# A change to a kernel

A Trainium2 kernel in raw Bass. Each change is traced through the code before it is run; then its result is given, and at the end why.

## The inputs

From the reference program:

~~~python
kernel_name = 'mk_seq_preln_d1_jaxref_r8_7f64cf'
_drawn_inputs = setup_inputs
def setup_inputs(seed: int=0):
    np.random.seed(seed)
    _w = jnp.asarray
    def _L0_attn_setup():
        import jax, jax.numpy as jnp
        import numpy as np
        B, S, D, H = (2, 256, 256, 16)
        HD = D // H
        def _alibi_slopes(num_heads):
            ratio = 2.0 ** (-8.0 / num_heads)
            return ratio ** jnp.arange(1, num_heads + 1, dtype=jnp.float32)
        key = jax.random.key(seed)
        ks = jax.random.split(key, 9)
        sd = 1.0 / np.sqrt(D)
        inp = {'x': jax.random.normal(ks[0], (B, S, D), dtype=jnp.float32)}
        for i, name in enumerate(['Wq', 'Wk', 'Wv', 'Wo']):
            inp[name] = jax.random.normal(ks[1 + i], (D, D), dtype=jnp.float32) * sd
        for i, name in enumerate(['bq', 'bk', 'bv', 'bo']):
            inp[name] = jax.random.normal(ks[5 + i], (D,), dtype=jnp.float32) * 0.02
        return inp
    _L0_attn_in = _L0_attn_setup()
    def _L0_ffn_setup():
        import jax, jax.numpy as jnp
        import numpy as np
        EPS = 1e-08
        def _quantize(w):
            gamma = jnp.mean(jnp.abs(w))
            return jnp.clip(jnp.round(w / (gamma + EPS)), -1.0, 1.0)
        def _bitlinear(x, w):
            return jnp.matmul(x, _quantize(w).T)
        key = jax.random.key(seed)
        k1, k2, k3, k4 = jax.random.split(key, 4)
        d, h = (256, 704)
        x = jax.random.normal(k1, (4, 256, d), dtype=jnp.float32)
        w1 = jax.random.normal(k2, (h, d), dtype=jnp.float32)
        w2 = jax.random.normal(k3, (h, d), dtype=jnp.float32)
        w3 = jax.random.normal(k4, (d, h), dtype=jnp.float32)
        return {'x': x, 'w1': w1, 'w2': w2, 'w3': w3}
    _L0_ffn_in = _L0_ffn_setup()
    _d = {'L0_attn_x': _L0_attn_in['x'], 'L0_attn_Wq': _L0_attn_in['Wq'], 'L0_attn_bq': _L0_attn_in['bq'], 'L0_attn_Wk': _L0_attn_in['Wk'], 'L0_attn_bk': _L0_attn_in['bk'], 'L0_attn_Wv': _L0_attn_in['Wv'], 'L0_attn_bv': _L0_attn_in['bv'], 'L0_attn_Wo': _L0_attn_in['Wo'], 'L0_attn_bo': _L0_attn_in['bo'], 'L0_ffn_w1': _L0_ffn_in['w1'], 'L0_ffn_w2': _L0_ffn_in['w2'], 'L0_ffn_w3': _L0_ffn_in['w3']}
    _x0 = _d['L0_attn_x']
    _d['L0_attn_x'] = jax.random.normal(jax.random.fold_in(jax.random.key(seed), 1), (1, 2048, 256), dtype=_x0.dtype)
    del _x0
    return _d
def setup_inputs(seed=0):
    import zlib
    import numpy as np
    out = dict(_drawn_inputs(seed))
    spreads = {}
    factors = {'L0_attn_bq': 6.572, 'L0_attn_bk': 8.0}
    for name, (base, spread) in spreads.items():
        noise = np.random.default_rng([zlib.crc32(name.encode()), seed]).standard_normal(out[name].shape)
        drawn = base * np.exp(spread * noise) if base else spread * noise
        out[name] = jnp.asarray(drawn.astype(out[name].dtype))
    for name, factor in factors.items():
        out[name] = (out[name] * factor).astype(out[name].dtype)
    return out
~~~

## The kernel

This version passes the check below. Parts that the changes do not touch are left out, as marked.

~~~python
import concourse.bass as bass
from concourse import mybir
from contextlib import ExitStack
def preln_layer(nc, x, Wq, bq, Wk, bk, Wv, bv, Wo, bo, w1, w2, w3, alibi, out):
    F32, F32R, BF16 = mybir.dt.float32, mybir.dt.float32r, mybir.dt.bfloat16
    ALU = mybir.AluOpType
    ACT = mybir.ActivationFunctionType
    AX = mybir.AxisListType
    _, T, D = x.shape
    FH = w1.shape[0]
    H = 16
    HD = D // H
    P = 128
    CH = 512
    NCH = T // CH
    TPC = CH // P
    G = 4
    NHG = H // G
    KT = D // P
    GM = NHG // KT
    FT = (FH + P - 1) // P
    FROWS = [min(P, FH - i * P) for i in range(FT)]
    HALF = CH // 2
    EPS = 1e-5
    QEPS = 1e-8
# ... lines 26 to 32 left out
    KSLOTS, QSLOTS, PSLOTS, KPOOL = 7, 3, 11, 5
    SBANKS, RING, SIDE_AFTER = 3, 4, 1
# ... lines 35 to 37 left out
    n_steps = [TPC * (c + 1) for c, _ in units]
    first_step = [sum(n_steps[:u]) for u in range(NU + 1)]
    NS = first_step[NU]
    phase0 = [first_step[c * NHG] for c in range(NCH)] + [NS]
    steps = [(u, j) for u in range(NU) for j in range(n_steps[u])]
# ... lines 43 to 50 left out
    def swap_step(u):
        v = u - 1
        return first_step[u] - (3 if n_steps[v] > TPC else 2)
# ... lines 54 to 58 left out
    def pre_groups(c):
        return ([("xT", c, k) for k in range(KT)] + [(w, c, m) for m in range(KT) for w in "kq"]
                + [("v", c, i) for i in range(TPC // 2)])
    weight_groups = [("w", i, k) for i in range(3) for k in range(2)]
    def post_groups(c):
        up = [[("up", c, h, m) for m in range(FT)] for h in range(2)]
# ... lines 65 to 85 stand in the diff
    def turn_weight(u, k):
        i, h, t = turn_of(u, k)
        return 0.16 + 0.44 * (1 if i < units[u][0] else (t + 1) / TPC)
    def vector_room(s):
        c, ph = units[steps[s][0]][0], s - phase0[units[steps[s][0]][0]]
        cost = SIDE_COST.get(side[s] and side[s][0], (0, 0))
# ... lines 92 to 94 left out
        if s in TERN_STEPS:
            room -= 1.5
        if c >= 1 and ph == POST_AT[c] + 3 or ph in (LN_AT[c], LN_AT[c] + 2):
            room -= 1.3
        if c >= 1 and ph == 5:
# ... lines 100 to 102 left out
    step_swap = [None] * NS
    for u in range(1, NU):
# ... lines 105 to 107 left out
        s, done = a, 0.0
        for k in range(n_turns(u)):
            while (done + weight[k] / 2) / sum(weight) > sum(room[:s - a + 1]) / sum(room):
                s += 1
# ... lines 112 to 123 stand in the diff
    tail_groups = [("ctxT",), late[0], ("ctxB",), late[1], *post[0:2], late[2], *post[2:]]
    order = head_groups + [g for g in side if g] + tail_groups
    number = {g: i for i, g in enumerate(order)}
    READS_LAST = {"gamma": "v", "ctxT": "v", "ctxB": "a", "xT": "a", "k": "a", "q": "a", "v": "v", "w": "a", "wo": "v",
                  "x2T": "v", "up": "v", "down": "v"}
    def reads_last(g):
        return "v" if g in head_splits else READS_LAST[g[0]]
    NHEAD, NTAIL0 = len(head_groups), len(order) - len(tail_groups)
    in_s_bank, prev_user, emptied = [], [], []
    last = {}
    for i, g in enumerate(order):
        b = (i if i < NHEAD else i - NTAIL0 if i >= NTAIL0 else 0) % (1 + SBANKS)
        in_s_bank.append(b)
        prev_user.append(last.get(b) if b else None)
        last[b] = i
        e = reads_last(g)
        emptied.append((e, 1 + sum(reads_last(q) == e for q in order[:i])))
    def ring_groups(groups):
        return [("side", *g) for g in groups if in_s_bank[number[g]] == 0]
# ... lines 143 to 156 stand in the diff
    for use in ring_use:
        turns_to.append(turns_to[-1] + (use[0] == "turn"))
        ready_to.append(ready_to[-1] + (use[0] != "side"))
    splits = [g for g in order if g[0] in "kq"]
    split_no = {g: i for i, g in enumerate(splits)}
    halves = [g for g in order if g[0] in ("x2T", "up")]
    half_no = {g: i for i, g in enumerate(halves)}
    ups = [g for g in order if g[0] == "up"]
    up_no = {g: i for i, g in enumerate(ups)}
    parts = nc.dram_tensor("parts", (2, NCH, NHG, HD, 2, G, CH), F32, kind="Internal").ap()
    alibi_parts = nc.dram_tensor("alibi_parts", (2, H, T), F32, kind="Internal").ap()
    rden_dram = nc.dram_tensor("rden_dram", (NCH, H, CH), F32, kind="Internal").ap()
    ctx_dram = nc.dram_tensor("ctx_dram", (NCH, NHG, G, 32, CH), F32, kind="Internal").ap()
    es = ExitStack()
    with es:
# ... lines 172 to 176 left out
        qst = sb("qst", [P, QSLOTS, G, CH], F32R)
        probs = sb("probs", [P, PSLOTS, CH])
        vals = sb("vals", [P, T // P, H, VW])
        xin = sb("xin", [P, TPC, D])
        xnT = sb("xnT", [P, KT, CH])
        wq_s, wk_s, wv_s, wo_s = (sb(n, [P, KT, D]) for n in ("wq_s", "wk_s", "wv_s", "wo_s"))
        w1T, w2T = sb("w1T", [P, KT, FH], F32R), sb("w2T", [P, KT, FH], F32R)
        w3T = sb("w3T", [P, FT, D], F32R)
# ... lines 185 to 192 left out
        xn2 = work[:, 1024:2048].rearrange("p (t n) -> p t n", t=TPC)
        x1 = work[:, 2048:3072].rearrange("p (t n) -> p t n", t=TPC)
# ... lines 195 to 211 left out
        x2T = sb("x2T", [P, 2, KT, HALF], F32R)
# ... lines 213 to 222 left out
        st = sb("st", [P, TPC, 6])
        mv = sb("mv", [P, TPC, 2])
# ... lines 225 to 227 left out
        rstd = sb("rstd", [P, TPC])
# ... lines 229 to 243 left out
        def hT_of(g):
            return hT_last if g[1:3] == (NCH - 1, 1) else hT[:, :, :, :]
# ... lines 246 to 250 left out
        x_in = sem("x_in")
# ... lines 252 to 272 left out
        rstd_ok = sem("rstd_ok")
        xn0_ok = sem("xn0_ok")
        xn_ok = sem("xn_ok")
        xn2_ok = sem("xn2_ok")
# ... lines 277 to 279 left out
        side_ready = sem("side_ready")
# ... lines 281 to 287 left out
        q_in = [sem(f"q_in{i}") for i in range(QSLOTS)]
# ... lines 289 to 306 left out
        lo_ok = sem("lo_ok")
# ... lines 308 to 313 left out
        def need_ring_bank(eng, x):
# ... lines 315 to 317 left out
            elif i >= 0 and ring_use[i][0] == "swap":
                eng.wait_ge(mT_ok, ring_use[i][1] + 1)
# ... lines 320 to 332 left out
        def need_side(eng, g):
            eng.wait_ge(side_ready, number[g] + 1)
        def need_empty(eng, g):
            e, n = emptied[number[g]]
            eng.wait_ge(side_a if e == "a" else side_v, n)
        @block.sync
        def _(sp):
            def load_x(c):
                if c >= 1:
                    need_side(sp, ("xT", c - 1, KT - 1))
                sp.dma_start(xin[:, :, :], x[0, c * CH:(c + 1) * CH, :].rearrange("(t p) d -> p t d", p=P))\
                    .then_inc(x_in, 16)
            def load_x1(c):
# ... lines 346 to 351 left out
                sp.dma_start(x1_of(c), x[0, c * CH:(c + 1) * CH, :].rearrange("(t p) d -> p t d", p=P))\
                    .then_inc(x1_in if c < NCH - 1 else xlast_in, 16)
            def store_parts(g):
                i = split_no[g]
                w = 0 if g[0] == "q" else 1
                need_split(sp, g)
                for part in range(2):
                    sp.dma_start(parts[w, g[1], g[2] * GM:(g[2] + 1) * GM, :, part, :, :], hi_lo(i)[:, part, :])\
                        .then_inc(parts_out[i % 2], 16)
# ... lines 361 to 365 left out
            def load_k(n):
                v, i = pieces[n]
                parts_there("k", i, units[v][1])
                if n >= KSLOTS:
                    pu, pi = pieces[n - KSLOTS]
                    sp.wait_ge(scores_ready, G * (first_step[pu] + TPC * pi + TPC))
                if n < KPOOL:
                    sp.wait_ge(k_rows, n + 1)
                elif n < KSLOTS:
                    sp.wait_ge(k_rows_v, n - KPOOL + 1)
                hg = units[v][1]
                src = part_rows(1, i, hg).rearrange("d p h n -> (d p) (h n)")
                for b in range(2):
                    sp.dma_start(kst[b * P // 2:b * P // 2 + R_HALF, n % KSLOTS, :, :].bitcast(F32), src)\
                        .then_inc(k_in[n % KSLOTS], 16)
                alibi_rows(n)
            def load_q(v):
                c, hg = units[v]
                parts_there("q", c, hg)
                if v >= QSLOTS:
                    sp.wait_ge(scores_ready, G * first_step[v - QSLOTS + 1])
                if v < QSLOTS:
                    sp.wait_ge(q_rows, v + 1)
                for a in range(2):
                    src = part_rows(0, c, hg)[:, a:a + 1, :, :].rearrange("d a h n -> d a (h n)")
                    sp.dma_start(qst[a * P // 2:a * P // 2 + R_HALF, v % QSLOTS, :, :].bitcast(F32),
                                 src.to_broadcast([HD, 2, G * CH])).then_inc(q_in[v % QSLOTS], 16)
            def first_half(g, part):
# ... lines 394 to 398 left out
                src = hi_lo(i)[0:G * HD, part, :]
                for b in range(2):
                    row = b * P // 2 + part if g[0] == "k" else part * P // 2 + b
                    end = row // (P // 2) * (P // 2) + R_HALF
                    if g[0] == "k":
                        sp.dma_start(kst[row:end:2, 0, :, :].bitcast(F32), src).then_inc(k_in[0], 16)
                    else:
                        sp.dma_start(qst[row:end:2, 0, :, :].bitcast(F32), src).then_inc(q_in[0], 16)
# ... lines 407 to 423 left out
            def load_ctx(c):
                sp.wait_ge(ctx_out, 16 * (NHG * (c + 1) - (c == NCH - 1)))
# ... lines 426 to 434 left out
            def spread_rden(c):
# ... lines 436 to 442 left out
                for m in range(KT):
                    r, h0 = ctx_rows(c, m), m * P // HD
                    rows = rden_dram[c, h0:h0 + r // HD, :].rearrange("h (a n) -> h a n", a=1)
                    sp.dma_start(den_c[0:r, m, :], rows.to_broadcast([r // HD, HD, CH])).then_inc(ctx_in, 16)
            def store_out(c, h):
                need_empty(sp, ("down", c, h))
                t0 = c * CH + h * HALF
                sp.dma_start(out[0, t0:t0 + HALF, :].rearrange("(t p) d -> p t d", p=P), fin)\
                    .then_inc(out_done, 16)
            def load_raw(i, w):
# ... lines 453 to 455 left out
                sp.dma_start(w_rows[i][0:FH - full, FT - 1, :], w[full:FH, :]).then_inc(raw_in[i], 16)
            load_x(0)
            for dst, src in ((w_raw[0], Wk), (w_raw[1], Wq)):
                sp.dma_start(dst, src.rearrange("(k p) n -> p k n", p=P)).then_inc(wqk_in, 16)
            sp.dma_start(al[:, 0, :], alibi).then_inc(al_in, 16)
            sp.dma_start(wv_s[:, :, :], Wv.rearrange("(k p) n -> p k n", p=P)).then_inc(w_in, 16)
            sp.dma_start(bv_b[:, :], bv.rearrange("(a n) -> a n", a=1).to_broadcast([P, D])).then_inc(w_in, 16)
            sp.wait_ge(pad_ok, 1)
            load_raw(0, w1)
            for dst, src in ((bias_k, bk), (bq_raw, bq)):
                for hg in range(NHG):
                    p0 = hg % GM * G * HD
                    sp.dma_start(dst[p0:p0 + G * HD, hg // GM:hg // GM + 1],
                                 src[hg * G * HD:(hg + 1) * G * HD].rearrange("(h d o) -> d h o", d=HD, o=1),
# ... lines 470 to 472 left out
            for part in range(2):
                sp.dma_start(alibi_parts[part, :, :].rearrange("h (i n) -> (h i) n", n=H * T // P),
                             al[:, 1 + part, :]).then_inc(al_out, 16)
# ... lines 476 to 482 left out
            first_half(("q", 0, 0), 1)
            store_parts(("k", 0, 0))
            store_parts(("q", 0, 0))
            load_k(1)
# ... lines 487 to 501 stand in the diff
            for n in range(3, len(pieces)):
                v, i = pieces[n]
                c = units[v][0]
# ... lines 505 to 511 left out
            for v in range(3, NU):
                c = units[v][0]
                s = max(0, first_step[max(0, v - QSLOTS + 1)] - 1)
# ... lines 515 to 517 left out
            for s, (u, j) in enumerate(steps):
                c, hg = units[u]
                ph = s - phase0[c]
                g = side[s - 1] if s else None
                if g and g[0] in "kq":
                    store_parts(g)
                if g and g[0] == "down":
                    store_out(g[1], g[2])
                for v in q_at.get(s, []):
                    load_q(v)
                for n in k_at.get(s, []):
                    load_k(n)
# ... lines 530 to 549 left out
            sp.wait_ge(out_done, 16 * 2 * NCH)
        @block.gpsimd
        def _(pool):
            chain = [0]
            def link(ins):
                chain[0] += 1
                ins.then_inc(pself, 1)
                pool.wait_ge(pself, chain[0])
# ... lines 558 to 566 left out
            for i in range(2):
                ins = nc.gpsimd.memset(w_rows[i][FROWS[FT - 1]:P, FT - 1, :], 0.0)
            ins.then_inc(pad_ok, 1)
            pool.wait_ge(pad_ok, 1)
            link(nc.gpsimd.memset(ident[:, :], 0.0))
            ins = nc.gpsimd.affine_select(out=ident[:, :], in_=ident[:, :], compare_op=ALU.not_equal, fill=1.0,
                                          base=0, pattern=[[-1, P]], channel_multiplier=1)
            ins.then_inc(ident_ok, 1)
            pool.wait_ge(ident_ok, 1)
            def power(n, t0=0, t1=TPC):
                pool.wait_ge(var_ok, n)
                nc.gpsimd.tensor_tensor(rstd[:, t0:t1], ve[:, t0:t1], mhalf[:, t0:t1], ALU.pow).then_inc(rstd_ok, 1)
                pool.wait_ge(rstd_ok, n)
            def key_rows(n):
                nc.gpsimd.memset(kst[:, n, :, :].bitcast(F32), 1.0).then_inc(k_rows, 1)
                pool.wait_ge(k_rows, n + 1)
            def query_zeros(n):
                link(nc.gpsimd.memset(qst[:, n, :, :].bitcast(F32), 0.0))
            def query_ones(n):
                nc.gpsimd.memset(qst[R_ALIBI:R_ALIBI + 2, n, :, :].bitcast(F32), 1.0).then_inc(q_rows, 1)
                pool.wait_ge(q_rows, n + 1)
# ... lines 588 to 600 left out
            def add_bo(c):
# ... lines 602 to 607 left out
                for t in range(TPC):
                    ins = nc.gpsimd.tensor_tensor(x1_of(c)[:, t, :], x1_of(c)[:, t, :], bo_b[:, :], ALU.add)
                    ins.then_inc(xb_ok, 1)
                    pool.wait_ge(xb_ok, TPC * c + t + 1)
            def split_hidden(g):
                i, m, rows = up_no[g], g[3], FROWS[g[3]]
                need_empty(pool, g)
                if m == 0 and i >= FT:
                    need_side(pool, ("down", ups[i - 1][1], ups[i - 1][2]))
                nc.gpsimd.tensor_copy(hT_of(g)[0:rows, 0, m, :], hid[0:rows, i % 2, :]).then_inc(hi_ok, 1)
                pool.wait_ge(hi_ok, i + 1)
                nc.gpsimd.tensor_tensor(hT_of(g)[0:rows, 1, m, :], hid[0:rows, i % 2, :],
                                        hT_of(g)[0:rows, 0, m, :].bitcast(F32), ALU.subtract).then_inc(lo_ok, 1)
                pool.wait_ge(lo_ok, i + 1)
# ... lines 622 to 628 left out
            def split_lo(g):
                i = split_no[g]
                need_empty(pool, g)
                hi, lo = qk_hl[:, i % 2, 0, :], qk_hl[:, i % 2, 1, :]
                nc.gpsimd.tensor_tensor(lo.bitcast(F32R), qk_f[:, :], hi, ALU.subtract).then_inc(split_ok, 1)
                need_split(pool, g)
            key_rows(1)
            query_zeros(1)
            power(2)
# ... lines 638 to 650 stand in the diff
                ph = s - phase0[c]
                g = side[s]
                if on_diag[s]:
                    for h in range(G):
                        clear_future(s, h)
                    pool.wait_ge(causal_ok, G * diag_before[s + 1])
                if g and g[0] in "kq":
                    split_lo(g)
                if g and g[0] == "up":
                    split_hidden(g)
                if 0 <= s - 2 < KPOOL - QSLOTS:
                    key_rows(QSLOTS + s - 2)
                if c >= 1 and ph == (6 if c < NCH - 1 else 2):
                    add_bo(c - 1)
                if ph == NORM_AT[c]:
                    norm_ctx(c - 1)
                if ph == 2 and c == NCH - 1:
# ... lines 668 to 670 left out
                if (c >= 1 and ph == POST_AT[c] + 2) or ph == LN_AT[c] + 1:
# ... lines 672 to 676 left out
        def _(act):
            def side_op(g):
# ... lines 679 to 698 left out
                elif kind == "w":
# ... lines 700 to 703 left out
                    else:
                        src = wb[:, 0:3 * D].rearrange("p (t n) -> p t n", t=3)
# ... lines 706 to 710 left out
                    for dst, src in outs:
                        ins = nc.scalar.activation(dst, src, ACT.Identity, bias=minus1[0:dst.shape[0], :])
                    ins.then_inc(side_a, 1)
                elif kind == "ctxB":
                    need_side(act, g)
                    act.wait_ge(ctx_ok, KT * NCH)
# ... lines 717 to 724 left out
                elif kind == "up":
                    i, rows = up_no[g], FROWS[g[3]]
# ... lines 727 to 731 left out
            def exps(s, h):
# ... lines 733 to 738 left out
                nc.scalar.activation(probs[:, n % PSLOTS, q0:CH], pS[:, n % SBANKS, q0:CH], ACT.Exp)\
# ... lines 740 to 745 left out
            def size_of_weights(i):
                act.wait_ge(wsum_ok, i + 1)
                act.wait_ge(raw_in[i], 32)
                wr = w_rows[i].rearrange("p t n -> p (t n)")
                nc.scalar.activation(w_abs[:, 0:wr.shape[1]], wr, ACT.Abs, accum_out=wsum[:, i:i + 1])\
                    .then_inc(wsum_ok, 1)
            act.wait_ge(wqk_in, 32)
            for dst, src, scale in ((wk_s, w_raw[0], 1.0), (wq_s, w_raw[1], HD ** -0.5)):
                nc.scalar.activation(dst[:, :, :].rearrange("p k (m d h) -> p (k m) d h", m=NHG, d=HD),
                                     src.rearrange("p k (m h d) -> p (k m) d h", m=NHG, d=HD), ACT.Copy, scale=scale)\
                    .then_inc(w_by_dim, 1)
            for g in head_first[:KT]:
                side_op(g)
            act.wait_ge(bias_in, 16 * 2 * NHG)
            nc.scalar.mul(bias_q[:, :], bq_raw[:, :], HD ** -0.5).then_inc(wsum_ok, 1)
            act.wait_ge(wsum_ok, 1)
# ... lines 762 to 768 stand in the diff
            for s, (u, j) in enumerate(steps):
                for h in range(G):
                    exps(s, h)
                    if h == SIDE_AFTER and side[s]:
# ... lines 773 to 788 stand in the diff
                w = bank(g)
                if kind == "xT":
                    if g[1] >= 1:
                        pe.wait_ge(xn_ok, g[1])
                    for t in range(TPC):
                        if g[1] == 0:
                            pe.wait_ge(xn0_ok, t + 1)
                        ins = pe.transpose(w[:, t * P:(t + 1) * P], xin[:, t, g[2] * P:(g[2] + 1) * P], ident[:, :])
                elif kind in "kq":
# ... lines 798 to 810 stand in the diff
                                            start=k == 0, stop=k == KT - 1)
                elif kind == "gamma":
                    pe.wait_ge(wsum_ok, 4)
                    ins = pe.matmul(w[:, 0:3], ones, wsum[:, 0:3], start=True, stop=True)
                elif kind == "w":
                    wb = w.bitcast(BF16)
                    if g[1] == 0 or g[1] == 1:
                        pe.wait_ge(tern_ok, 3)
                        for t, r in enumerate(FROWS):
                            ins = pe.transpose(wb[:, t * P:t * P + r], tern_v[g[1]][0:r, t, g[2] * P:(g[2] + 1) * P],
                                               identb[0:r, 0:r])
                    else:
                        for i in range(3):
                            f = 3 * g[2] + i
                            r = FROWS[f]
                            for m in range(KT):
                                ins = pe.transpose(wb[0:r, i * D + m * P:i * D + (m + 1) * P],
                                                   tern_v[2][:, m, f * P:f * P + r], identb[:, :])
                elif kind == "ctxT":
                    pe.wait_ge(ctx_saved, NU)
                    for t in range(TPC):
                        ins = pe.transpose(w[:, t * P:(t + 1) * P], ctx_raw[:, t * P:(t + 1) * P], ident[:, :])
                elif kind == "ctxB":
                    need_empty(pe, ("ctxT",))
                    for t in range(TPC):
                        ins = pe.transpose(w[:, t * P:(t + 1) * P], ctx_n[:, t, :], ident[:, :])
                elif kind == "wo":
# ... lines 838 to 840 left out
                    if g[1] == NCH - 1:
                        need_empty(pe, ("ctxB",))
                    for i in range(2):
                        t = 2 * g[2] + i
                        for m in range(KT):
                            ins = pe.matmul(w[:, i * D:(i + 1) * D], ctx_c[:, m, t * P:(t + 1) * P], wo_s[:, m, :],
                                            start=m == 0, stop=m == KT - 1)
                elif kind == "x2T":
                    pe.wait_ge(xn2_ok, g[1] + 1 + (g[2] if g[1] == NCH - 1 else 0))
                    for k in range(KT):
                        for i in range(2):
                            ins = pe.transpose(w[:, k * HALF + i * P:k * HALF + (i + 1) * P],
                                               xn2[:, 2 * g[2] + i, k * P:(k + 1) * P], ident[:, :])
                elif kind == "up":
                    need_empty(pe, ("x2T", g[1], g[2]))
                    m, r = g[3], FROWS[g[3]]
                    for i, wT in enumerate((w1T, w2T)):
                        for k in range(KT):
                            for part in range(2):
                                ins = pe.matmul(w[0:r, i * HALF:(i + 1) * HALF], wT[:, k, m * P:m * P + r],
# ... lines 861 to 875 stand in the diff
                if k == 0:
                    pe.wait_ge(q_in[u % QSLOTS], q_loads(u))
                n = piece0[u] + i
                if h == 0 and t == 0:
# ... lines 880 to 883 left out
                pe.matmul(max_bank(x)[:, 0:N], qst[0:R_MAX, u % QSLOTS, h, t * P:(t + 1) * P],
                          kst[0:R_MAX, n % KSLOTS, h, 0:N], start=True, stop=True).then_inc(max_ready, 1)
            def swap_max(u):
                x = ("swap", u)
                need_ring_bank(pe, x)
                pe.wait_ge(nm_ok, u + 1)
                pe.transpose(max_bank(x)[0:2 * G * TPC, 0:P], nm_hl[:, :, :].rearrange("p a k -> p (a k)"), ident[:, :])\
                    .then_inc(max_ready, 1)
            def scores(s, h):
                u, j = steps[s]
                n = G * s + h
                if n >= SBANKS:
                    pe.wait_ge(probs_ready, n - SBANKS + 1)
# ... lines 897 to 901 left out
                pe.matmul(pS[:, n % SBANKS, q0:CH], kst[0:R_END, sl, h, b:b + P],
                          qst[0:R_END, u % QSLOTS, h, q0:CH], start=True, stop=True).then_inc(scores_ready, 1)
            def weighted(s):
# ... lines 905 to 908 left out
                for h in range(G):
# ... lines 910 to 913 left out
                    pe.matmul(pO[32 * h:32 * h + VW, q0:CH], vals[:, j, units[u][1] * G + h, :],
                              probs[:, (G * s + h) % PSLOTS, q0:CH], start=j == 0, stop=j == n_steps[u] - 1)\
# ... lines 916 to 918 left out
                pe.transpose(pM[:, 0, 0:P], ident[:, :], ident[:, :])
            for g in head_first:
                side_group(g)
            pe.wait_ge(const_ok, 1)
# ... lines 923 to 939 stand in the diff
                        max_turn(*use)
                    if h == SIDE_AFTER and side[s]:
                        side_group(side[s])
# ... lines 943 to 950 stand in the diff
            for g in tail_groups:
                side_group(g)
        @block.vector
        def _(dve):
            chain = [0]
            def link(ins):
                chain[0] += 1
                ins.then_inc(vself, 1)
                dve.wait_ge(vself, chain[0])
            def variances(src, t0, t1):
# ... lines 961 to 976 stand in the diff
            def split_head(g):
                i = split_no[g]
                dve.wait_ge(head_hi, i + 1)
                b = (bias_k if g[0] == "k" else bias_q)[:, g[2]:g[2] + 1]
                nc.vector.scalar_tensor_tensor(out=hi_lo(i)[:, 1, :].bitcast(F32R), in0=bank(g), scalar=b,
                                               in1=hi_lo(i)[:, 0, :], op0=ALU.add, op1=ALU.subtract)\
                    .then_inc(side_v, 1)
            def side_op(g):
                kind = g[0]
                if kind == "v":
                    need_side(dve, g)
                    t0 = g[1] * TPC + 2 * g[2]
                    for t in range(2):
                        ins = nc.vector.tensor_tensor(vals[:, t0 + t, :, 0:HD],
                                                      bank(g)[:, t * D:(t + 1) * D].rearrange("p (h d) -> p h d", h=H),
                                                      bv_b[:, :].rearrange("p (h d) -> p h d", h=H), ALU.add)
                    ins.then_inc(side_v, 1)
                elif kind == "wo":
# ... lines 995 to 997 left out
                    t0 = 2 * g[2]
                    rows = x1_of(g[1])
                    nc.vector.tensor_tensor(rows[:, t0:t0 + 2, :], bank(g).rearrange("p (t n) -> p t n", t=2),
                                            rows[:, t0:t0 + 2, :], ALU.add).then_inc(side_v, 1)
                    need_empty(dve, g)
                    variances(rows, t0, t0 + 2)
# ... lines 1004 to 1007 left out
                elif kind == "gamma":
                    need_side(dve, g)
                    for i, half in ((0, 0.5), (1, -0.5)):
                        ins = nc.vector.tensor_scalar(thr[:, i, 0:3], bank(g)[:, 0:3], half / (FH * D), half * QEPS,
                                                      ALU.mult, ALU.add)
                    ins.then_inc(side_v, 1)
                    need_empty(dve, g)
                elif kind == "ctxT":
                    need_side(dve, g)
                    src = bank(g).rearrange("p (x r) -> p x r", r=32)
                    link(nc.vector.reciprocal(rd[:, :], src[:, :, HD]))
                    for t in range(TPC):
                        by_head = rd[:, t * G:(t + 1) * G].rearrange("p (h o) -> p h o", o=1)
                        ins = nc.vector.tensor_tensor(ctx_n[:, t, P - G * HD:P].rearrange("p (h d) -> p h d", h=G),
                                                      src[:, t * G:(t + 1) * G, 0:HD],
                                                      by_head.to_broadcast([P, G, HD]), ALU.mult)
                    ins.then_inc(side_v, 1)
                elif kind == "x2T":
                    dve.wait_ge(half_a, half_no[g] + 1)
                    nc.vector.tensor_tensor(x2T_of(g)[:, 1, :, :], bank(g).rearrange("p (k n) -> p k n", k=KT),
                                            x2T_of(g)[:, 0, :, :].bitcast(F32), ALU.subtract).then_inc(side_v, 1)
                elif kind == "up":
                    i, m, rows = up_no[g], g[3], FROWS[g[3]]
                    dve.wait_ge(half_a, half_no[g] + 1)
                    if i >= 2:
                        dve.wait_ge(lo_ok, i - 1)
                    nc.vector.scalar_tensor_tensor(out=hid[0:rows, i % 2, :], in0=th[0:rows, i % 2, :], scalar=1.0,
                                                   in1=bank(g)[0:rows, HALF:CH], op0=ALU.add, op1=ALU.mult)\
                        .then_inc(side_v, 1)
                elif kind == "down":
# ... lines 1038 to 1041 left out
                    nc.vector.scalar_tensor_tensor(out=fin, in0=bank(g).rearrange("p (t n) -> p t n", t=2), scalar=0.5,
                                                   in1=x1_of(g[1])[:, 2 * g[2]:2 * g[2] + 2, :],
                                                   op0=ALU.mult, op1=ALU.add).then_inc(side_v, 1)
            def split_hidden(g):
                i, m, rows = up_no[g], g[3], FROWS[g[3]]
                need_empty(dve, g)
# ... lines 1048 to 1055 stand in the diff
                                        hT_of(g)[0:rows, 0, m, :].bitcast(F32), ALU.subtract).then_inc(lo_ok, 1)
            def max_turn(u, k):
                i, h, t = turn_of(u, k)
                x = ("turn", u, k)
# ... lines 1060 to 1063 left out
                dst = pm[:, u % 2, h * TPC + t, i:i + 1]
                if i < units[u][0]:
                    nc.vector.tensor_reduce(dst, bank, AX.X, ALU.max).then_inc(max_free, 1)
                else:
                    sc = bank[:, 0:(t + 1) * P]
                    nc.vector.tensor_tensor_reduce(out=sc, in0=sc, in1=mask[:, CH - (t + 1) * P:CH], scale=1.0,
                                                   scalar=NEG, op0=ALU.add, op1=ALU.max, accum_out=dst)\
                        .then_inc(max_free, 1)
            def negate(u):
                dve.wait_ge(max_free, turns_to[use_no[("turn", u, n_turns(u) - 1)] + 1])
                if u >= 1:
                    dve.wait_ge(max_ready, ready_to[use_no[("swap", u - 1)] + 1])
                link(nc.vector.tensor_reduce(nm[:, :], pm[:, u % 2, :, 0:units[u][0] + 1], AX.X, ALU.max, negate=True))
                link(nc.vector.tensor_scalar(nm_hl[:, 0, :].bitcast(F32R), nm[:, :], SHIFT, None, ALU.add))
                nc.vector.scalar_tensor_tensor(out=nm_hl[:, 1, :].bitcast(F32R), in0=nm[:, :], scalar=SHIFT,
                                               in1=nm_hl[:, 0, :], op0=ALU.add, op1=ALU.subtract).then_inc(nm_ok, 1)
            def split_max(u):
                x = ("swap", u)
                dve.wait_ge(max_ready, ready_to[use_no[x] + 1])
                if u >= 1:
                    dve.wait_ge(m_in, 16 * u)
                nc.vector.tensor_copy(mT[:, :], max_bank(x)[0:2 * G * TPC, 0:P]).then_inc(mT_ok, 1)
# ... lines 1086 to 1091 left out
            dve.wait_ge(x_in, 16)
            variances(xin, 0, TPC)
            var_eps()
            normalise(xin, xin, 1, each=xn0_ok)
# ... lines 1096 to 1098 left out
            nc.vector.tensor_tensor(al[:, 2, :].bitcast(F32R), al[:, 0, :], al[:, 1, :], ALU.subtract)\
# ... lines 1100 to 1105 left out
            dve.wait_ge(x_in, 32)
            variances(xin, 0, TPC)
            var_eps()
            split_head(("k", 0, 1))
            split_head(("q", 0, 1))
            normalise(xin, xin, 2).then_inc(xn_ok, 1)
            dve.wait_ge(w_in, 32)
            side_op(("v", 0, 0))
# ... lines 1114 to 1123 stand in the diff
                ph = s - phase0[c]
                for h in range(G):
                    for use in turns_after(s, h):
# ... lines 1127 to 1134 stand in the diff
                    if not second:
                        if n == 1:
                            dve.wait_ge(tern_ok, 1)
                        nc.vector.tensor_scalar(tern_v[i], w_rows[i], thr[:, 0, i:i + 1], None, ALU.is_gt)\
# ... lines 1139 to 1141 left out
                        nc.vector.scalar_tensor_tensor(out=tern_v[i], in0=w_rows[i], scalar=thr[:, 1, i:i + 1],
                                                       in1=tern_v[i], op0=ALU.is_ge, op1=ALU.add).then_inc(tern_ok, 1)
                if s == TERN_STEPS[-1] + 1:
                    dve.wait_ge(tern_ok, 3)
# ... lines 1146 to 1161 stand in the diff
                    link(nc.vector.memset(ctx_n[:, :, 0:P - G * HD], 0.0))
                if s + 1 < NS and step_swap[s + 1]:
                    negate(step_swap[s + 1])
            for g in tail_groups:
                side_op(g)
                if g in (("wo", NCH - 1, 0), ("x2T", NCH - 1, 0)):
                    h = int(g[0] == "x2T")
                    rstds += 1
                    normalise(xn2, x1_of(g[1]), rstds, 2 * h, 2 * h + 2).then_inc(xn2_ok, 1)
                if g[0] == "up":
# ... lines 1172 to 1199 left out
~~~

## The check

Each version is built for the chip and then run in the instruction-level simulator with its race detector on. The run must end, and the outputs must be finite and agree with the reference within bounds. A version can fail by a data race, a semaphore race, a deadlock, NaN or inf, wrong values, a read of memory that it has not written, or a refusal by the build. The simulator fills memory that was never written with NaN and refuses most reads of bytes that still belong to an earlier tile. The race detector takes semaphore waits and drains, with what follows from them, as order. Queue order serves between TensorE's matmuls and transposes, except in the row-tile case below; on another engine it does not order a compute instruction's write after an earlier compute instruction's read, whatever the distance. It also counts as data races, when nothing orders them, two engines on one PSUM bank and 32-partition quadrant, reads included; two matmuls from different row tiles of one tiling mode into one bank and quadrant; and two Pool instructions in which different Q7 cores both read or both write the same 16 partitions, the cores being counted from each operand's start partition. A wait on an engine's compute instruction covers its earlier compute instructions. Most reads of SBUF or PSUM bytes last written under another tensor's name are refused, padding included.

## Change 1, to the kernel above

~~~diff
--- before.py
+++ after.py
@@ -65,21 +65,21 @@
         if c == NCH - 1:
             return ([("wo", c, 0), ("wo", c, 1), ("x2T", c, 0)] + up[0][:2] + [("x2T", c, 1)] + up[0][2:]
                     + up[1][:2] + [("down", c, 0)] + up[1][2:] + [("down", c, 1)])
-        return ([("wo", c, 0), ("wo", c, 1), None, None, ("x2T", c, 0)] + up[0]
-                + [("x2T", c, 1), ("down", c, 0)] + up[1] + [None, None, ("down", c, 1)])
+        return ([("wo", c, 0), ("wo", c, 1), None, None, None, ("x2T", c, 0)] + up[0]
+                + [("x2T", c, 1), ("down", c, 0)] + up[1] + [None, ("down", c, 1)])
     POST_AT, NORM_AT = [None, 10, 22, 41], [None, 8, 19, 39]
     late = [("up", NCH - 2, 1, FT - 2), ("up", NCH - 2, 1, FT - 1), ("down", NCH - 2, 1)]
     side = [None] * NS
     for c in range(NCH):
         lst = pre_groups(c + 1) if c + 1 < NCH else []
         if c == 0:
-            lst = lst[6:] + [None, ("gamma",)] + [None] * 6
+            lst = [None, lst[6], lst[7], ("gamma",), None, lst[4], None, lst[5], None, None]
         lst = lst + (weight_groups if c == 0 else [None] * (POST_AT[c] - len(lst)) + post_groups(c - 1))
         for i, g in enumerate(lst):
             if g and g not in late:
                 side[phase0[c] + i] = g
     LN_AT = {0: 12, 1: 27, 2: -9, 3: -9}
-    TERN_STEPS, EARLY_TURNS = range(4, 10), 2
+    TERN_STEPS, EARLY_TURNS = range(4, 10), [3, 2, 2, 2, 2]
     SIDE_COST = {"xT": (0.9, 0), "k": (1.7, 0), "q": (1.7, 0), "v": (1.7, 0.6), "w": (0.4, 0), "wo": (1.7, 1.4), "gamma": (0.4, 0.3),
                  "x2T": (0.4, 0.6), "up": (0.9, 0.4), "down": (2.6, 0.6)}
     STEP_COST = 1.0, 1.7
@@ -112,12 +112,19 @@
             step_turns[s].append((u, k))
             done += weight[k]
         step_swap[b] = u
+    def swap_after(s, h):
+        if h == 0 and s and step_swap[s - 1] and n_steps[step_swap[s - 1] - 1] > TPC:
+            return step_swap[s - 1]
+        if h == G - 1 and step_swap[s] and n_steps[step_swap[s] - 1] == TPC:
+            return step_swap[s]
+        return None
     def turns_after(s, h):
         t = step_turns[s]
         return t[(len(t) * h + G - 1) // G:(len(t) * (h + 1) + G - 1) // G]
     head_first = pre_groups(0)[:-1]
-    head_between = {3 + 2 * i: g for i, g in enumerate(pre_groups(0)[-1:] + pre_groups(1)[:6])}
-    head_groups = head_first + list(head_between.values())
+    V01, XT, K10, Q10 = pre_groups(0)[-1], pre_groups(1)[:KT], ("k", 1, 0), ("q", 1, 0)
+    head_between = {3: (V01, 0), 5: (V01, 1), 6: (XT[0], None), 7: (XT[1], None), 10: (K10, 0), 12: (K10, 1), 15: (Q10, 0)}
+    head_groups = head_first + [V01, *XT, K10, Q10]
     head_splits = [g for g in head_first if g[0] in "kq"]
     WARM_UP = 30
     post = post_groups(NCH - 1)
@@ -143,14 +150,14 @@
     ring_use = ring_groups(head_first)
     for k in range(n_turns(0)):
         ring_use += [("turn", 0, k)]
-        ring_use += ring_groups([head_between[k]] if k in head_between else [])
+        ring_use += ring_groups([head_between[k][0]] if k in head_between and not head_between[k][1] else [])
     ring_use += [("swap", 0)]
     for s in range(NS):
         for h in range(G):
             ring_use += [("turn", *use) for use in turns_after(s, h)]
             if h == SIDE_AFTER and side[s]:
                 ring_use += [("side", *side[s])]
-        ring_use += [("swap", step_swap[s])] if step_swap[s] else []
+            ring_use += [("swap", swap_after(s, h))] if swap_after(s, h) else []
     ring_use += ring_groups(tail_groups)
     use_no = {x: i for i, x in enumerate(ring_use)}
     turns_to, ready_to = [0], [0]
@@ -487,15 +494,13 @@
             load_q(1)
             store_parts(("k", 0, 1))
             store_parts(("q", 0, 1))
-            store_parts(("k", 1, 0))
-            store_parts(("q", 1, 0))
             load_m(0)
-            store_parts(("k", 1, KT - 1))
-            store_parts(("q", 1, KT - 1))
+            load_k(2)
+            load_q(2)
+            store_parts(K10)
+            store_parts(Q10)
             load_raw(1, w2)
             sp.dma_start(w_rows[2], w3.rearrange("(t p) n -> p t n", p=P)).then_inc(raw_in[2], 32)
-            load_k(2)
-            load_q(2)
             sp.dma_start(wo_s[:, :, :], Wo.rearrange("(k p) n -> p k n", p=P)).then_inc(wo_in, 16)
             sp.dma_start(bo_b[:, :], bo.rearrange("(a n) -> a n", a=1).to_broadcast([P, D])).then_inc(wo_in, 16)
             k_at, q_at = {}, {}
@@ -638,13 +643,10 @@
             pool.wait_ge(xn_ok, 1)
             query_ones(1)
             key_rows(2)
-            for g in pre_groups(1)[2:6]:
-                split_lo(g)
-            for n in range(2, QSLOTS):
-                query_zeros(n)
-                query_ones(n)
-            for n in range(3, QSLOTS):
-                key_rows(n)
+            query_zeros(2)
+            query_ones(2)
+            split_lo(K10)
+            split_lo(Q10)
             powers = 2
             for s, (u, j) in enumerate(steps):
                 c = units[u][0]
@@ -762,7 +764,7 @@
             for g in head_first[KT:KT + len(head_splits)]:
                 side_op(g)
             size_of_weights(0)
-            for g in head_between.values():
+            for g in (*XT, K10, Q10):
                 side_op(g)
             for i in range(2):
                 act.wait_ge(parts_out[i], PART_DMAS * 16 * 2)
@@ -773,16 +775,19 @@
                         side_op(side[s])
                 if j == 0 and u >= 1:
                     save_ctx(u - 1)
-                if s < 2:
-                    size_of_weights(1 + s)
+                if s in (1, 2):
+                    size_of_weights(s)
             save_ctx(NU - 1)
             for g in tail_groups:
                 side_op(g)
         @block.tensor
         def _(pe):
-            def side_group(g):
+            def side_group(g, piece=None):
                 kind = g[0]
-                if in_s_bank[number[g]] == 0:
+                own = range(2) if piece is None else [piece]
+                if piece == 1:
+                    pass
+                elif in_s_bank[number[g]] == 0:
                     need_ring_bank(pe, ("side", *g))
                 elif prev_user[number[g]] is not None:
                     need_empty(pe, order[prev_user[number[g]]])
@@ -798,13 +803,13 @@
                     need_empty(pe, ("xT", g[1], KT - 1))
                     if g[1:] == (0, 0):
                         pe.wait_ge(w_by_dim, 1 if kind == "k" else 2)
-                    for k in range(KT):
+                    for k in own:
                         ins = pe.matmul(w, (wk_s if kind == "k" else wq_s)[:, k, g[2] * P:(g[2] + 1) * P],
                                         xnT[:, k, :], start=k == 0, stop=k == KT - 1)
                 elif kind == "v":
                     if g[1:] == (0, 0):
                         pe.wait_ge(w_in, 32)
-                    for i in range(2):
+                    for i in own:
                         t = 2 * g[2] + i
                         for k in range(KT):
                             ins = pe.matmul(w[:, i * D:(i + 1) * D], xnT[:, k, t * P:(t + 1) * P], wv_s[:, k, :],
@@ -861,15 +866,15 @@
                                                 x2T_of(g)[:, part, k, :], start=k == 0 and part == 0,
                                                 stop=k == KT - 1 and part == 1)
                 elif kind == "down":
-                    for i in range(2):
-                        for f in range(FT):
-                            if i == 0:
-                                pe.wait_ge(lo_ok, up_no[("up", g[1], g[2], f)] + 1)
-                            for part in range(2):
-                                ins = pe.matmul(w[:, i * D:(i + 1) * D], hT_of(g)[:, part, f, i * P:(i + 1) * P],
-                                                w3T[:, f, :], start=f == 0 and part == 0,
-                                                stop=f == FT - 1 and part == 1)
-                ins.then_inc(side_ready, 1)
+                    for f, i in [(f, i) for i in range(2) for f in range(FT - 1)] + [(FT - 1, i) for i in range(2)]:
+                        if i == 0:
+                            pe.wait_ge(lo_ok, up_no[("up", g[1], g[2], f)] + 1)
+                        for part in range(2):
+                            ins = pe.matmul(w[:, i * D:(i + 1) * D], hT_of(g)[:, part, f, i * P:(i + 1) * P],
+                                            w3T[:, f, :], start=f == 0 and part == 0,
+                                            stop=f == FT - 1 and part == 1)
+                if piece != 0:
+                    ins.then_inc(side_ready, 1)
             def max_turn(u, k):
                 i, h, t = turn_of(u, k)
                 c = units[u][0]
@@ -923,17 +928,19 @@
             for k in range(n_turns(0)):
                 max_turn(0, k)
                 if k in head_between:
-                    side_group(head_between[k])
+                    side_group(*head_between[k])
             swap_max(0)
+            side_group(Q10, 1)
             pe.wait_ge(rows_ok, 1)
-            for g in head_groups:
-                if in_s_bank[number[g]] > 0:
-                    need_empty(pe, g)
             for s, (u, j) in enumerate(steps):
-                early = EARLY_TURNS if j == 0 and u <= NHG else 0
+                early = EARLY_TURNS[u] if j == 0 and u <= NHG else 0
                 for h in range(early):
                     for use in turns_after(s, h):
                         max_turn(*use)
+                if s == 0:
+                    for g in head_groups:
+                        if in_s_bank[number[g]] > 0:
+                            need_empty(pe, g)
                 for h in range(G):
                     scores(s, h)
                     for use in turns_after(s, h) if h >= early else ():
@@ -943,8 +950,8 @@
                     if h == 2 and s and s % 2 == 0:
                         weighted(s - 2)
                         weighted(s - 1)
-                if step_swap[s]:
-                    swap_max(step_swap[s])
+                    if swap_after(s, h):
+                        swap_max(swap_after(s, h))
             weighted(NS - 2)
             weighted(NS - 1)
             pe.wait_ge(probs_ready, G * NS)
@@ -961,16 +968,20 @@
                 for t in range(t0, t1):
                     ins = nc.vector.bn_stats(st[:, t, :], src[:, t, :])
                 link(ins)
+                means(t0, t1)
+            def means(t0, t1):
                 for t in range(t0, t1):
                     ins = nc.vector.bn_aggr(mv[:, t, :], st[:, t, :])
                 link(ins)
             def var_eps(t0=0, t1=TPC):
                 nc.vector.tensor_scalar(ve[:, t0:t1], mv[:, t0:t1, 1], EPS, None, ALU.add).then_inc(var_ok, 1)
+            def scale_row(dst, src, t):
+                return nc.vector.tensor_scalar(dst[:, t, :], src[:, t, :], mv[:, t, 0:1], rstd[:, t:t + 1],
+                                               ALU.subtract, ALU.mult)
             def normalise(dst, src, n, t0=0, t1=TPC, each=None):
                 dve.wait_ge(rstd_ok, n)
                 for t in range(t0, t1):
-                    ins = nc.vector.tensor_scalar(dst[:, t, :], src[:, t, :], mv[:, t, 0:1], rstd[:, t:t + 1],
-                                                  ALU.subtract, ALU.mult)
+                    ins = scale_row(dst, src, t)
                     if each is not None:
                         ins.then_inc(each, 1)
                 return ins
@@ -1048,8 +1059,8 @@
                 dve.wait_ge(lo_ok, i)
                 if m == 0 and g[1:3] == (NCH - 1, 0):
                     need_side(dve, ("down", ups[i - 1][1], ups[i - 1][2]))
-                if m == FT - 1 and g[1:3] == (NCH - 1, 1):
-                    nc.vector.memset(hT_of(g)[rows:P, :, m, :].bitcast(F32), 0.0)
+                if m == 0 and g[1:3] == (NCH - 1, 1):
+                    nc.vector.memset(hT_of(g)[FROWS[FT - 1]:P, :, FT - 1, :].bitcast(F32), 0.0)
                 nc.vector.tensor_copy(hT_of(g)[0:rows, 0, m, :], hid[0:rows, i % 2, :]).then_inc(hi_ok, 1)
                 dve.wait_ge(hi_ok, i + 1)
                 nc.vector.tensor_tensor(hT_of(g)[0:rows, 1, m, :], hid[0:rows, i % 2, :],
@@ -1114,10 +1125,9 @@
             dve.wait_ge(const_ok, 1)
             for k in range(n_turns(0)):
                 max_turn(0, k)
-                if head_between.get(k) == ("v", 0, 1):
-                    side_op(("v", 0, 1))
             negate(0)
             split_max(0)
+            side_op(V01)
             rstds = 2
             for s, (u, j) in enumerate(steps):
                 c = units[u][0]
@@ -1127,8 +1137,28 @@
                         max_turn(*use)
                     if h == SIDE_AFTER and side[s]:
                         side_op(side[s])
-                if step_swap[s]:
-                    split_max(step_swap[s])
+                    if swap_after(s, h):
+                        split_max(swap_after(s, h))
+                    if c >= 1 and ph == POST_AT[c] + 3:
+                        if h == 0:
+                            rstds += 1
+                            dve.wait_ge(rstd_ok, rstds)
+                        ins = scale_row(xn2, x1, h)
+                        if h == TPC - 1:
+                            ins.then_inc(xn2_ok, 1)
+                    if ph == LN_AT[c]:
+                        if h == 0:
+                            dve.wait_ge(x_in, 16 * (c + 3))
+                        ins = nc.vector.bn_stats(st[:, h, :], xin[:, h, :])
+                        if h == TPC - 1:
+                            link(ins)
+                    if ph == LN_AT[c] + 2:
+                        if h == 0:
+                            rstds += 1
+                            dve.wait_ge(rstd_ok, rstds)
+                        ins = scale_row(xin, xin, h)
+                        if h == TPC - 1:
+                            ins.then_inc(xn_ok, 1)
                 if s in TERN_STEPS:
                     n, second = divmod(s - TERN_STEPS[0], 2)
                     i = (2, 0, 1)[n]
@@ -1146,16 +1176,9 @@
                     nc.vector.memset(vals[:, T // P // 2:T // P, :, HD:VW], 1.0).then_inc(gt_ok, 1)
                 if ph == 5 and c >= 1:
                     invert(c - 1)
-                if c >= 1 and ph == POST_AT[c] + 3:
-                    rstds += 1
-                    normalise(xn2, x1, rstds).then_inc(xn2_ok, 1)
                 if ph == LN_AT[c]:
-                    dve.wait_ge(x_in, 16 * (c + 3))
-                    variances(xin, 0, TPC)
+                    means(0, TPC)
                     var_eps()
-                if ph == LN_AT[c] + 2:
-                    rstds += 1
-                    normalise(xin, xin, rstds).then_inc(xn_ok, 1)
                 if u == NU - 1 and j == 5:
                     invert(c)
                 if u == NU - 1 and j == 6:
~~~

### Trace

1. The diff in order, without judgement.
   - `post_groups`: three `None` before `x2T`, one before the last `down`. Step count unchanged.
   - `side` for c = 0 is re-laid. `EARLY_TURNS` becomes a list.
   - `swap_after(s, h)` is new. `head_between` maps a turn to `(group, piece)`, and `head_groups` shrinks to `head_first + [V01, *XT, K10, Q10]`.
   - `ring_use`: head entries only where the piece is falsy, and the swap moves inside the `h` loop.
   - SP: `load_k(2)`/`load_q(2)` move earlier, and the stores of ("k",1,1) and ("q",1,1) leave the head.
   - Pool: only `split_lo(K10)` and `split_lo(Q10)` remain in the head.
   - ACT: the head side ops omit V01, and `size_of_weights` moves to steps 1 and 2.
   - PE: `side_group(g, piece)`, the `down` loop order, the head turns, and the place of the `need_empty` loop.
   - DVE: `means`, `scale_row`, per-`h` normalise pieces, the memset of `hT_last` padding, and `side_op(V01)` after `split_max(0)`.

2. Head numbering. `KT` = 2 and `TPC` = 4, so `pre_groups(0)` holds xT ×2, k/q ×4 and v ×2, which is 8 groups. `head_first` has indices 0 to 6: xT0, xT1, k00, q00, k01, q01, v00. Then V01 = 7, XT = 8 and 9, K10 = 10, Q10 = 11, so `NHEAD` = 12. `b = i % (1 + SBANKS)` = i % 4 gives V01 bank 3, XT banks 0 and 1, K10 bank 2, Q10 bank 3. `prev_user` of Q10 is therefore 7, V01. K10's is 6 (v00), XT1's is 5 (q01), and V01's is 3 (q00).

3. PE head loop. Turn 3 runs V01 piece 0, waiting for q00's emptying, which `split_head` gives before the turns. Turn 5 runs piece 1: `if piece == 1: pass`, and `side_ready` rises to 8. Turns 6 and 7 run XT0 and XT1; XT0 goes through the ring and XT1 waits for q01, already emptied. Turns 10 and 12 run K10's `k` = 0 and 1, with `start` only on the first, and bank 2 is touched by nothing between. `side_ready` counts each group once and in numeric order. This part closes.

4. Turn 15 is `(Q10, 0)`. Piece is 0, so `piece == 1` is false. `in_s_bank` is 3, so the branch taken is `need_empty(pe, order[prev_user[number[g]]])`, that is `need_empty(pe, V01)`. Who empties V01, and when? `READS_LAST["v"]` is "v", so the wait is on `side_v`. Its threshold is 1 plus the earlier "v" readers: k00, q00, k01, q01 are `head_splits` (4) and v00 makes 5, so n = 6.

5. DVE increments of `side_v` in the head: four `split_head` calls (two printed, and the first two must precede for the printed counts to hold) and `side_op(("v", 0, 0))`, total 5. The sixth is `side_op(V01)`. The removed lines had it inside the turn loop, after turn 3. It now comes after `for k in range(n_turns(0)): max_turn(0, k)`, `negate(0)` and `split_max(0)`.

6. Can DVE reach it without PE passing turn 15's side group? `split_max(0)` begins `dve.wait_ge(max_ready, ready_to[use_no[("swap", 0)] + 1])`. `ready_to` rises for every use that is not "side": G·TPC = 16 turns and one swap give 17. The seventeenth increment is that of `pe.transpose(...)` in `swap_max(0)`. On PE, `swap_max(0)` stands after the whole turn loop, hence after `side_group(Q10, 0)`. PE waits at `side_v >= 6` with `max_ready` at 16, while DVE waits at `max_ready >= 17` with `side_v` at 5. The cycle is closed.

7. Could the exact turn count, whose definition is left out, loosen this? The old map used key 15 and built a full `head_groups`, so turn 15 exists; more turns would still precede `swap_max(0)`. Could another increment serve `side_v`? Every other DVE `side_op` is in the step loop after `split_max(0)`, and ACT increments `side_a`. The later `side_group(Q10, 1)` skips the wait but is behind the blocked piece. Nothing printed releases either engine.

8. The `down` loop. FT = 6, so the order is i = 0 with f = 0..4, i = 1 with f = 0..4, then f = 5 for both. Both halves are 256 fp32 columns of one 2 KiB bank over 128 partitions. `start` at f = 0, i = 1 is a first matmul. The Trainium skill's PSUM page says such a matmul clears the written bits of the whole bank in its quadrants, so the i = 0 matmul of f = 5, part 0, overwrites the sum of f = 0..4. Part 1 then adds to that alone. Rows of the first 128 tokens in each half would lose five sixths of the hidden terms. On the chip this would be wrong values, but `down` runs only in the step loop, after the head.

9. V01's pieces share bank 3: i = 0 is complete before i = 1 starts, so the clear harms nothing there. The full-bank read waits for `side_ready` at piece 1.

10. `size_of_weights(s)` for s = 1, 2 gives i = 1, 2 as before. `gamma` needs `wsum_ok` 4 and is placed at index 3 of the phase-0 list. PE issues it at step 3, after ACT's step 2 can finish. No cycle appears in the printed lines.

11. The memset of `hT_last` padding moves to m = 0, rows 64 to 127 of f = 5, before `down` reads them. The operands start at partition 64, and the writes of real rows stop at 64. `scale_row` per `h` keeps the `rstd_ok` wait at h = 0 and increments on the last of four, which covers the earlier ones. Both close.

12. Weighing. Two faults were found. The circular wait in the head is met on every schedule, before any attention step. The bit clearing in `down` would give wrong numbers on the chip but lies behind it. No unordered access was found in the printed head before turn 15. The forecast is a deadlock: PE at Q10's wait for V01, DVE at `split_max(0)`.

Verdict before the run: it deadlocks (chance of passing: 2 in 100).

### Result

The version deadlocked.

~~~text
DeadlockException: Deadlock detected!
simulate(): machine quiescent with 18 timeline(s) still parked — deadlock:
  core 0 I-112: parked on SemWait { wait: SyncWait { sync_type: semaphore, id: 153, ant_name: Some("mT_ok"), wait_mode: sem_ge_imm, wait_value: Some(1), wait_reg: None }, receive_overhead_ns: 0 }
  core 0 I-1492: parked on SemWait { wait: SyncWait { sync_type: semaphore, id: 131, ant_name: Some("side_ready"), wait_mode: sem_ge_imm, wait_value: Some(12), wait_reg: None }, receive_overhead_ns: 4 }
  core 0 I-3828: parked on SemWait { wait: SyncWait { sync_type: semaphore, id: 133, ant_name: Some("side_v"), wait_mode: sem_ge_imm, wait_value: Some(6), wait_reg: None }, receive_overhead_ns: 12 }
  core 0 I-591: parked on SemWait { wait: SyncWait { sync_type: semaphore, id: 132, ant_name: Some("side_a"), wait_mode: sem_ge_imm, wait_value: Some(6), wait_reg: None }, receive_overhead_ns: 35 }
  core 0 I-8860: parked on SemWait { wait: SyncWait { sync_type: semaphore, id: 150, ant_name: Some("max_ready"), wait_mode: sem_ge_imm, wait_value: Some(17), wait_reg: None }, receive_overhead_ns: 7 }
[cut]
~~~

## Trying a fix

Steps 4 to 6: the `side_v` 6 wait is PE's for V01, and `max_ready` 17 is DVE's for `swap_max(0)`. V01 must be emptied before `split_max(0)`. Step 8's wrong sums come from the new `down` order, so each half must finish before the other starts.

~~~diff
--- before.py
+++ after.py
@@ -867,5 +867,5 @@
                                                 stop=k == KT - 1 and part == 1)
                 elif kind == "down":
-                    for f, i in [(f, i) for i in range(2) for f in range(FT - 1)] + [(FT - 1, i) for i in range(2)]:
+                    for f, i in [(f, i) for i in range(2) for f in range(FT)]:
                         if i == 0:
                             pe.wait_ge(lo_ok, up_no[("up", g[1], g[2], f)] + 1)
@@ -1126,7 +1126,7 @@
             for k in range(n_turns(0)):
                 max_turn(0, k)
+            side_op(V01)
             negate(0)
             split_max(0)
-            side_op(V01)
             rstds = 2
             for s, (u, j) in enumerate(steps):
~~~

PE gives turn 15's `max_ready` and V01's `side_ready` before Q10 waits, so DVE can now give `side_v` 6 and PE goes on to the swap. `down` again sums each half without a clear between. No count changes. The risk is a second fault that the early stop hid, in the moved swaps, the later `xn2` normalise or the left-out load schedule. The printed orders of ring uses agree, so passing is likelier than not. Chance of passing: 73 in 100.

The patched version passed the check.

The run confirms that the cycle is gone and that no other fault shows. The patched version was not run on a chip. The patch cures both faults, though no run tested the `down` hunk alone. It gives up emptying V01 behind the swap and deferring f = 5. The cause's "must be emptied before `split_max(0)`" is false: placing Q10 in bank 1, last used by XT[1], which ACT empties without the swap, would also break the cycle. The try's "each half must finish before the other starts" is too strict as well: with `start` only on the first matmul of i = 0 and `stop` only on the last of i = 1, the columns of i = 1 find their written bits clear and overwrite, so the interleaved order would also sum rightly.

## Why change 1 failed

The rule comes from the code: a wait cannot be met by an increment queued behind a wait on the waiter's own later instruction. Before the change, `side_op(("v", 0, 1))` ran inside DVE's turn loop, so bank 3 was emptied before the swap was needed. Since the cycle is one of real semaphore waits, a chip would hang too (not run).

The trace in hindsight. The forecast was right, by the right cause; steps 4 to 6 decided it.

Step 7 is false in "Every other DVE `side_op` is in the step loop": `side_op(("v", 0, 0))` stands before the turns and is one of the 5, and the tail calls stand after the loop.

Step 8 is false in "five sixths": f = 0..4 holds 640 of 704 hidden terms, ten elevenths. It is also false in "`down` runs only in the step loop": `tail_groups` holds `down` groups too.

Its clearing fault stands in the code but was not reached by the failing run. The patched version removes it by finishing all f of one half before the other half starts. Step 5 took two `split_head` calls from left-out lines; the wait value 6 agrees with its count.

To carry over. When a change moves the instruction that empties a PSUM bank later on its engine, recompute the bank's next user from the numbering and check that this user does not stand before something the moved instruction now waits for. When matmuls of two groups in one bank are interleaved, check that no later `start` clears the written bits of a group still open.
